# A change to a kernel

A Trainium2 kernel in raw Bass. Each change is traced through the code before it is run; then its result is given, and at the end why.

## The inputs

The reference program's inputs, by name, type and shape:

~~~text
x: float32 [16, 128, 512]
ctx_1024: float32 [16, 2048, 512]
L0_xattn_wq: float32 [512, 512]
L0_xattn_bq: float32 [512]
L0_xattn_wk: float32 [512, 512]
L0_xattn_bk: float32 [512]
L0_xattn_wv: float32 [512, 512]
L0_xattn_bv: float32 [512]
L0_xattn_wo: float32 [512, 512]
L0_xattn_bo: float32 [512]
L0_attn_in_proj_w: float32 [2048, 512]
L0_attn_conv_w: float32 [1024, 4]
L0_attn_conv_b: float32 [1024]
L0_attn_x_proj_w: float32 [64, 1024]
L0_attn_dt_proj_w: float32 [1024, 32]
L0_attn_dt_proj_b: float32 [1024]
L0_attn_A_log: float32 [1024, 16]
L0_attn_D: float32 [1024]
L0_attn_out_proj_w: float32 [512, 1024]
L0_attn_mlp_w1: float32 [2048, 512]
L0_attn_mlp_b1: float32 [2048]
L0_attn_mlp_w2: float32 [512, 2048]
L0_attn_mlp_b2: float32 [512]
L0_attn_norm1_w: float32 [512]
L0_ffn_cond: float32 [4, 2048, 256]
L0_ffn_mask: float32 [4, 2048]
L0_ffn_W_shared: float32 [512, 512]
L0_ffn_W_expert: float32 [512, 512]
L0_ffn_W_gate: float32 [512, 7]
L0_ffn_bias: float32 [512]
~~~

## The kernel

This version passes the check below. Parts that the changes do not touch are left out, as marked.

~~~python
from contextlib import ExitStack
import numpy as np
import concourse.bass as bass
from concourse import mybir
F32 = mybir.dt.float32
F32R = mybir.dt.float32r
ALU = mybir.AluOpType
ACT = mybir.ActivationFunctionType
AX = mybir.AxisListType
P = 128
LN_EPS = 1e-5
RMS_EPS = 1e-6
class Chain:
    def __init__(self, eng, sem):
        self.eng, self.sem, self.base, self.n = eng, sem, 0, 0
# ... lines 16 to 20 left out
        self.base, self.n = i * per_iteration + before, 0
    def leave(self, per_iteration, iterations, before):
        assert self.n == per_iteration, (self.n, per_iteration)
        self.base, self.n = 0, before + per_iteration * iterations
def cross_attention(nc, x, wq_t, bq, ctx_t, wk_t, wv_t, bk, bv, bo, q_dram, attn_dram, x_dram, heads, semaphores):
    batches, width, keys = ctx_t.shape
    chunks = width // P
# ... lines 28 to 43 left out
    group = 4
    q_steps = batches // group
    T = group * queries
    assert q_steps == 4 and x.shape == (batches, queries, width)
    with ExitStack() as ctx:
        def sb(name, shape, dt=F32):
            return ctx.enter_context(nc.sbuf_tensor(name, shape, dt))
        def sem(name):
            return semaphores.enter_context(nc.semaphore(name))
# ... lines 53 to 72 left out
        stats, moments = sb("q_stats", [P, group, 6]), sb("q_moments", [P, group, 2])
        rstd = sb("q_rstd", [P, group])
        bo_rows = sb("bo_rows", [P, width])
# ... lines 76 to 84 left out
        xn = prob_sums[:]
        scores = ctx.enter_context(nc.psum_tensor("scores", [P, BANKS, QW], F32))
        misc = scores[:, 0, :]
        turned_ps, q_ps = scores[:, 0:group, :], scores[:, group:group + 2, :]
# ... lines 89 to 91 left out
        wk_loaded, wv_loaded, bias_loaded = sem("a_wk_loaded"), sem("a_wv_loaded"), sem("a_bias_loaded")
# ... lines 93 to 102 left out
        summed, pv_done = sem("a_summed"), sem("pv_done")
# ... lines 104 to 109 left out
        xn_ready, turned = sem("q_xn_ready"), sem("q_turned")
# ... lines 111 to 117 stand in the diff
        q_v = q_dram.rearrange("(s b) p g t -> s p b g t", b=group)
# ... lines 119 to 126 left out
        def run_sync(sp):
# ... lines 128 to 138 left out
            for dst, src in ((bq_sb, bq), (bk_sb, bk), (bv_sb, bv)):
                sp.dma_start(dst[:], src).then_inc(bias_loaded, 16)
            sp.dma_start(v_sb[:, 0:chunks, :], wk_t.rearrange("(k p) o -> p k o", p=P)).then_inc(wk_loaded, 16)
# ... lines 142 to 148 stand in the diff
            sp.wait_ge(q_stored, 16)
# ... lines 150 to 186 left out
        def run_gpsimd(pool):
# ... lines 188 to 204 left out
            def add_bo(i):
                pool.wait_ge(x_tile_loaded, (i + 1) * 16)
                pool.tensor_tensor(x_tile, x_tile, bo_rows[:], ALU.add).then_inc(bo_added, 1)
            for i in range(q_steps):
# ... lines 209 to 215 stand in the diff
            with pool.Fori(1, batches) as i:
# ... lines 217 to 222 left out
        def run_scalar(act):
# ... lines 224 to 229 left out
            def take_queries(i, g):
                if g == 0 and i > 0:
                    act.wait_ge(q_stored, i * 16)
                act.wait_ge(product_ready, i * chunks + g + 1)
# ... lines 234 to 240 stand in the diff
                if i + 1 < q_steps:
# ... lines 242 to 277 left out
            def split_weights(n, loaded, hi, lo):
                dve.wait_ge(loaded, 16)
                raw = v_sb[:, n * chunks:(n + 1) * chunks, :]
                dve.tensor_copy(hi[:], raw).then_inc(weights_high, 1)
                dve.wait_ge(weights_high, n + 1)
                dve.tensor_tensor(lo[:], raw, hi[:].bitcast(F32), ALU.subtract).then_inc(weights_split, 1)
# ... lines 284 to 578 left out
def mamba(nc, x, attn_dram, wo_t, w_in_t, conv_w, conv_b, w_x_t, w_dt_t, dt_b, a_log, d_skip,
          w_out_t, norm_w, x1_dram, zm_dram, semaphores):
    batches, seq, width = x.shape
    inner = w_out_t.shape[0]
    taps = conv_w.shape[2]
    rank = w_dt_t.shape[0]
    states = a_log.shape[2]
    chunks, inner_chunks = width // P, inner // P
    group = 2
    steps = batches // group
    T = group * seq
    pairs = inner_chunks // 2
    SG = 2
    groups = states // SG
    units = groups * pairs
    rows = rank + 2 * states
# ... lines 595 to 601 left out
    POOL_LOW = (26, 31)
    POOL_DT_H0 = 30
    ACT_LOG1, ACT_SQUARES, ACT_XN, ACT_XN_T, ACT_SCALE, ACT_TAP, ACT_U = 1, 8, 7, 9, 13, (11, 12, 14, 16), 17
    ACT_Z, ACT_DBC, ACT_ABS, ACT_EXP = (18, 20, 26, 29), 19, (22, 25), (23, 28)
    ACT_ROUND, ACT_LOG0, ACT_GATE = (24, 30), 27, 4
# ... lines 607 to 613 stand in the diff
        def sb(name, shape, dt=F32):
            return ctx.enter_context(nc.sbuf_tensor(name, shape, dt))
        def psum(name, shape):
# ... lines 617 to 626 stand in the diff
        zeros = sb("b_zeros", [P, SG * 2 * group])
        stats, moments = sb("b_stats", [P, group, 6]), sb("b_moments", [P, group, 2])
        eps_ln, eps_rms = sb("b_eps_ln", [P, group]), sb("b_eps_rms", [P, group])
        minus_half = sb("b_minus_half", [P, group])
# ... lines 631 to 653 stand in the diff
        y_ps = psum("b_y", [P, 512])
        work = psum("b_work", [P, 3, 512])
# ... lines 656 to 664 left out
        z_product, z_taken = sem("b_z_product"), sem("b_z_taken")
        u_ready, gate_ready = sem("b_u_ready"), sem("b_gate_ready")
# ... lines 667 to 673 left out
        dt_ready, dt_u_ready = sem("b_dt_ready"), sem("b_dt_u_ready")
        decay_ready = sem("b_decay_ready")
        drive_ready = sem("b_drive_ready")
        scanned = sem("b_scanned")
        y_part, y_part_pool = sem("b_y_part"), sem("b_y_part_pool")
        summed = sem("b_summed")
        y_ready = sem("b_y_ready")
        out_ready, sum_ready = sem("b_out_ready"), sem("b_sum_ready")
# ... lines 682 to 687 left out
        x_v, x1_v, zm_v = (t.rearrange("(s b) t d -> s t b d", b=group) for t in (x, x1_dram, zm_dram))
# ... lines 689 to 704 left out
        def run_steps(eng, front, body, finish):
            front(0, 0)
            body(0, 0, True, False)
            for i in range(1, steps - 1):
# ... lines 709 to 715 stand in the diff
# ... lines 716 to 755 left out
            def body(i, par, first, last):
# ... lines 757 to 762 left out
                for g in range(groups - LATE_GROUPS, groups):
                    if not first:
                        wait_for_c_product(sp, i - 1, LAST_PAIR_AT + g)
# ... lines 766 to 771 stand in the diff
                if not last:
                    store_bc(j)
                    for g in range(groups - LATE_GROUPS):
# ... lines 775 to 787 stand in the diff
# ... lines 788 to 806 left out
            def weigh_out(t):
                pool.wait_ge(out_loaded, OUT_LOADED)
                pool.wait_ge(squared, (t + 1) * group)
                make_rstd(t, out_rstd, mean_sq[:], eps_rms, out_rstd_ready)
                pool.tensor_tensor(mix[:], mix[:], norm_sb[:].unsqueeze(1).to_broadcast([P, group, width]),
                                   ALU.mult).then_inc(weighted, 1)
# ... lines 813 to 838 left out
            def body(i, par, first, last):
                j = i + 1
                for m in range(units):
# ... lines 842 to 863 left out
                    if not last:
                        if m == POOL_RSTD:
                            norm_rstd(j)
                        if m in POOL_LOW:
                            rounding_error(j, POOL_LOW.index(m))
# ... lines 869 to 876 stand in the diff
                    act.wait_ge(sum_ready, t * group + b + 1)
                    act.activation(squares, mix[:, b, :], ACT.Square, scale=float(width) ** -0.5,
                                   accum_out=mean_sq[:, b:b + 1]).then_inc(squared, 1)
                    act.wait_ge(squared, t * group + b + 1)
            def scale_out(t):
                act.wait_ge(weighted, t + 1)
                for b in range(group):
                    ins = act.activation(mix[:, b, :], mix[:, b, :], ACT.Copy, scale=out_rstd[:, b:b + 1])
                ins.then_inc(zm_ready, 1)
# ... lines 886 to 905 left out
            def silu_u(j, par):
                for h in range(2):
                    act.wait_ge(x_taken, j * pairs + (h + 1) * (pairs // 2))
                    hc = slice(h * half, (h + 1) * half)
                    ins = act.activation(u[:, par, hc, :], u[:, par, hc, :], ACT.Silu)
# ... lines 911 to 921 stand in the diff
                    act.wait_ge(bc_stored, j * 16)
                act.copy(dt_low[0:rank, :], work[0:rank, 0, 0:T])
                act.copy(bc_rows[rank:rows, :], work[rank:rows, 0, 0:T]).then_inc(dbc_ready, 1)
# ... lines 925 to 963 left out
            def body(i, par, first, last):
                j = i + 1
                for m in range(units):
# ... lines 967 to 990 left out
                    else:
                        if m == ACT_SQUARES:
                            take_squares(i - 1)
# ... lines 994 to 999 stand in the diff
# ... lines 1000 to 1011 left out
                    if m in ACT_ROUND:
                        round_sum(j, ACT_ROUND.index(m))
                    if m == ACT_LOG0:
# ... lines 1015 to 1024 stand in the diff
            dve.sem_inc(y_ready, 1)
# ... lines 1026 to 1059 left out
            def end_pair(i, par, p):
# ... lines 1061 to 1068 stand in the diff
                if not last:
                    dve.wait_ge(dt_ready, t * 2 + 4)
                for b in range(group):
                    dve.wait_ge(out_ready, t * group + b + 1)
                    dve.tensor_tensor(mix[:, b, :], work[:, b, :], xn[:, par, b, :], ALU.add).then_inc(sum_ready, 1)
# ... lines 1074 to 1087 left out
            def body(i, par, first, last):
                j = i + 1
                chain.base, chain.n = (i + 1) * FRONT_LINKS, 0
                for m in range(units):
# ... lines 1092 to 1117 left out
                    if m in DVE_CONV:
# ... lines 1119 to 1128 stand in the diff
            pe.wait_ge(wo_loaded, WO_LOADED)
# ... lines 1130 to 1187 left out
            def project_out(i, par, p, last):
                pe.wait_ge(y_ready, i * pairs + p + 2)
                if p == 0:
                    pe.wait_ge(out_loaded, OUT_LOADED)
# ... lines 1192 to 1198 stand in the diff
            def front(j, par):
# ... lines 1200 to 1218 left out
            def body(i, par, first, last):
                j = i + 1
                for m in range(units):
# ... lines 1222 to 1235 left out
                    if not last:
# ... lines 1237 to 1246 left out
                        if m in PE_IN_Z:
# ... lines 1248 to 1258 stand in the diff
    chunks, hidden_chunks = width // P, hidden // P
    group = 2
    steps = batches // group
    T = group * P
    LOWEST = -3.4e38
    LAG = 3
    piece = 2
# ... lines 1266 to 1272 stand in the diff
            return ctx.enter_context(nc.sbuf_tensor(name, shape, dt))
# ... lines 1274 to 1317 stand in the diff
        h_hi_ready, h_lo_ready = sem("c_h_hi_ready"), sem("c_h_lo_ready")
        h_used = sem("c_h_used")
        zm_biased = sem("c_zm_biased")
        mix_ready, squared, rms_ready = sem("c_mix_ready"), sem("c_squared"), sem("c_rms")
# ... lines 1322 to 1324 left out
        w_s_loaded, w_s_high, w_s_split = sem("c_w_s_loaded"), sem("c_w_s_high"), sem("c_w_s_split")
        gate_ready, gate_taken = sem("c_gate_ready"), sem("c_gate_taken")
        logits_ready, exp_ready = sem("c_logits_ready"), sem("c_exp_ready")
# ... lines 1328 to 1366 stand in the diff
            def body(i, par, first, last):
                if first:
                    return
                if not last:
                    sp.wait_ge(mix_ready, i * group + group)
                    sp.dma_start(zm[:, 1 - par], zm_v[i + 1]).then_inc(zm_loaded, 16)
                sp.wait_ge(ffn_taken, i * group + 1)
                sp.dma_start(out_v[i - 1], out_sb[:]).then_inc(out_stored, 16)
                sp.wait_ge(out_stored, (i + 1) * 16)
                sp.dma_start(x1[:], x1_v[i]).then_inc(x1_loaded, 16)
            run_steps(sp, body)
# ... lines 1378 to 1386 stand in the diff
            pool.memset(minus_half[:], -0.5).then_inc(ready, 1)
            pool.memset(logits[:], LOWEST).then_inc(ready, 1)
# ... lines 1389 to 1403 stand in the diff
                pool.tensor_tensor(out[:], out[:], minus_half[:], ALU.pow).then_inc(done, 1)
            def body(t, par, first, last):
                pool.wait_ge(consts_loaded, CONSTS_LOADED)
# ... lines 1407 to 1412 stand in the diff
                make_rstd(t, rstd, moments[:, :, 1], eps_ln, rstd_ready)
# ... lines 1414 to 1421 stand in the diff
                    act.wait_ge(zm_turned, i * group + b + 1)
                    act.copy(zm_hi[:, :, b * P:(b + 1) * P],
                             turned_ps[:, b, :].rearrange("p (k t) -> p k t", t=P)).then_inc(zm_hi_ready, 1)
            def take_squares(t):
                for b in range(group):
                    act.wait_ge(mix_ready, t * group + b + 1 + group)
                    act.activation(squares, mix[:, b, :], ACT.Square, scale=float(width) ** -0.5,
                                   accum_out=mean_sq[:, b:b + 1]).then_inc(squared, 1)
                    act.wait_ge(squared, t * group + b + 1)
# ... lines 1431 to 1436 left out
            def exponentials(t):
                act.wait_ge(logits_ready, t + 1)
                for b in range(group):
                    ins = act.activation(exps[:, b, :], top[:, b, :], ACT.Exp, bias=neg_top[:, b:b + 1],
# ... lines 1441 to 1447 stand in the diff
                    act.wait_ge(h_lo_ready, i * hidden_chunks + m + 1)
# ... lines 1449 to 1454 stand in the diff
                    if m == ACT_XF:
# ... lines 1456 to 1460 left out
            run_steps(act, body)
# ... lines 1462 to 1484 stand in the diff
                    dve.tensor_copy(w_s_hi[:, 2 * n:2 * n + 2, :], w_s_raw[n]).then_inc(w_s_high, 1)
            def split_zm(i):
                for b in range(group):
                    cols = slice(b * P, (b + 1) * P)
                    dve.wait_ge(zm_hi_ready, i * group + b + 1)
                    dve.tensor_tensor(zm_lo[:, :, cols], turned_ps[:, b, :].rearrange("p (k t) -> p k t", t=P),
                                      zm_hi[:, :, cols].bitcast(F32), ALU.subtract).then_inc(zm_lo_ready, 1)
# ... lines 1492 to 1551 left out
            def finish(t, b):
                dve.wait_ge(ffn_ready, t * group + b + 1)
                chain(dve.scalar_tensor_tensor(out_sb[:, b, :], experts_ps[:, 1, :], token_weight[:, b:b + 1],
# ... lines 1555 to 1571 stand in the diff
# ... lines 1572 to 1580 left out
                    if m == DVE_WEIGHTS:
# ... lines 1582 to 1592 stand in the diff
            take_gate(steps - 1)
# ... lines 1594 to 1601 stand in the diff
                if waits:
# ... lines 1603 to 1621 left out
# ... lines 1622 to 1627 stand in the diff
# ... lines 1628 to 1656 left out
            def expert(t, b):
                for k in range(chunks):
                    ins = pe.matmul(experts_ps[:, 1, :], xf_t[:, k, b * P:(b + 1) * P], w_e[:, k, :],
# ... lines 1660 to 1665 stand in the diff
                    if m >= LAG:
# ... lines 1667 to 1683 left out
            gate(steps - 1)
# ... lines 1685 to 1690 stand in the diff
# ... lines 1691 to 1693 left out
    x1_dram = nc.dram_tensor("x1_scratch", (batches, seq, width), F32).ap()
    zm_dram = nc.dram_tensor("zm_scratch", (batches, seq, width), F32).ap()
    with ExitStack() as semaphores:
        attention = cross_attention(nc, i["x"], i["xattn_wq"], i["xattn_bq"], i["ctx"], i["xattn_wk"], i["xattn_wv"],
                                    i["xattn_bk"], i["xattn_bv"], i["xattn_bo"], q_dram, attn_dram, x_dram, 16,
                                    semaphores)
# ... lines 1700 to 1728 stand in the diff
# ... lines 1729 to 1755 left out
~~~

## The check

Each version is built for the chip and then run in the instruction-level simulator with its race detector on. The run must end, and the outputs must be finite and agree with the reference within bounds. A version can fail by a data race, a semaphore race, a deadlock, NaN or inf, wrong values, a read of memory that it has not written, or a refusal by the build. The simulator fills memory that was never written with NaN and refuses most reads of bytes that still belong to an earlier tile.

## Change 1, to the kernel above

~~~diff
--- before.py
+++ after.py
@@ -111,7 +111,7 @@
         xn_hi_ready, xn_lo_ready = sem("q_xn_hi_ready"), sem("q_xn_lo_ready")
         product_ready, q_ready = sem("q_product_ready"), sem("q_ready")
         q_stored = sem("q_stored")
-        bo_loaded, x_tile_loaded = sem("a_bo_loaded"), sem("a_x_tile_loaded")
+        x_tile_loaded = sem("a_x_tile_loaded")
         bo_added, x_stored = sem("a_bo_added"), sem("a_x_stored")
         ctx_v = ctx_t.rearrange("b (k p) s -> b p k s", p=P)
         x_v = x.rearrange("(s b) t d -> s t b d", b=group)
@@ -142,7 +142,7 @@
             sp.dma_start(v_sb[:, chunks:2 * chunks, :], wv_t.rearrange("(k p) o -> p k o", p=P)
                          ).then_inc(wv_loaded, 16)
             load_x(2)
-            sp.dma_start(bo_rows[:], bo.partition_broadcast(P)).then_inc(bo_loaded, 16)
+            sp.dma_start(bo_rows[:], bo.partition_broadcast(P)).then_inc(bias_loaded, 16)
             sp.wait_ge(xn_ready, 1)
             load_x(3)
             store_queries(0)
@@ -209,7 +209,7 @@
                 make_rstd(i)
             low_part(0, 0)
             low_part(1, 1)
-            pool.wait_ge(bo_loaded, 16)
+            pool.wait_ge(bias_loaded, 4 * 16)
             add_bo(0)
             for s in range(2, blocks):
                 low_part(s, s % 2)
@@ -234,7 +234,7 @@
                 act.activation(q_out[:, :, g, :], q_ps[:, g % 2, :].rearrange("p (b t) -> p b t", t=P),
                                ACT.Identity, bias=bq_sb[:, g:g + 1]).then_inc(q_ready, 1)
             high_queries(0)
-            act.wait_ge(bias_loaded, 3 * 16)
+            act.wait_ge(bias_loaded, 4 * 16)
             for i in range(q_steps):
                 take_queries(i, 0)
                 take_queries(i, 1)
@@ -607,7 +607,7 @@
     ACT_FIRST_Z = (0, 1, 2)
     DVE_SUM, DVE_X1, DVE_CONV = 5, (2, 4), (11, 12, 13, 15)
     LATE_GROUPS = 3
-    POOL_C, POOL_C_LAST = (10, 11, 12, 16, 19), (9, 12, 17, 20, 25, 28)
+    POOL_C, POOL_C_LAST = (10, 11, 12, 16, 19), (9, 12, 26, 28)
     C_BEHIND = 2
     bc_dram = nc.dram_tensor("bc_scratch", (steps, 2 * states, T), F32).ap()
     with ExitStack() as ctx:
@@ -617,10 +617,7 @@
             return ctx.enter_context(nc.psum_tensor(name, shape, F32))
         def sem(name):
             return semaphores.enter_context(nc.semaphore(name))
-        wo = sb("b_wo", [P, chunks, width])
-        w_in = sb("b_w_in", [P, chunks, 2 * inner])
-        w_x = sb("b_w_x", [P, inner_chunks, rows])
-        w_dt = sb("b_w_dt", [rank + 1, inner])
+        xn = sb("b_xn", [P, 2, group, width])
         conv_w_sb, conv_b_sb = sb("b_conv_w", [P, inner_chunks, taps]), sb("b_conv_b", [P, inner_chunks])
         a_neg, d_sb = sb("b_a", [P, inner_chunks, states]), sb("b_d", [P, inner_chunks])
         ident = sb("b_ident", [P, P])
@@ -631,23 +628,27 @@
         wait_taker = sb("b_wait_taker", [P, 1])
         shift_ln = sb("b_shift_ln", [P, group])
         rstd, out_rstd, mean_sq = sb("b_rstd", [P, group]), sb("b_out_rstd", [P, group]), sb("b_mean_sq", [P, group])
+        wo = sb("b_wo", [P, chunks, width])
+        w_in = sb("b_w_in", [P, chunks, 2 * inner])
+        w_x = sb("b_w_x", [P, inner_chunks, rows])
+        w_dt = sb("b_w_dt", [rank + 1, inner])
         dt_low = sb("b_dt_low", [rank + 1, T])
         attn = sb("b_attn", [P, group, chunks, P])
         x1 = sb("b_x1", [P, group, width])
-        xn = sb("b_xn", [P, 2, group, width])
         xn_t = sb("b_xn_t", [P, chunks, T])
         u = sb("b_u", [P, 2, inner_chunks, T])
-        gate = sb("b_gate", [P, 2, inner_chunks, T])
-        bc_rows = sb("b_bc_rows", [rows, T])
+        gate_even = sb("b_gate_even", [P, inner_chunks, T])
         dt = sb("b_dt", [P, 2, inner_chunks, T])
         dt_u = sb("b_dt_u", [P, inner_chunks, T])
         bc = sb("b_bc", [P, groups, 2, SG, T])
         drive = sb("b_drive", [P, 4, SG, 2, T])
+        bc_rows = sb("b_bc_rows", [rows, T])
         mix = sb("b_mix", [P, group, width])
+        norm_sb = sb("b_norm", [P, width])
         spare = sb("b_spare", [P, group * width])
         d_diag = sb("b_d_diag", [P, inner_chunks, P])
         w_out = sb("b_w_out", [P, inner_chunks, width])
-        norm_sb = sb("b_norm", [P, width])
+        gate = (gate_even, sb("b_gate_odd", [P, inner_chunks, T]))
         e_neg = (x1[:].rearrange("p b d -> p (b d)"), mix[:].rearrange("p b d -> p (b d)"))
         e_round = (attn[:].rearrange("p b g t -> p (b g t)"), spare[:])
         squares = spare[:, 0:width]
@@ -709,7 +710,7 @@
                 body(i, i % 2, False, False)
             body(steps - 1, 1, False, True)
             finish()
-        def run_sync(sp, store_last, wait_for_scores):
+        def run_sync(sp, store_last, wait_for_scores, load_first):
             sp.sem_inc(zm_stored, 32)
             sp.dma_start(attn[:], attn_v[0]).then_inc(attn_loaded, 16)
             wo_v = wo_t.rearrange("(k p) o -> p k o", p=P)
@@ -766,6 +767,11 @@
                     load_bc(i, g)
                 if not last:
                     store_x1(j)
+                else:
+                    sp.wait_ge(dt_ready, i * 2 + 1)
+                    sp.wait_ge(z_product, steps * pairs)
+                    load_first(lambda unit: sp.wait_ge(scanned, i * units + unit + 1),
+                               lambda unit: sp.wait_ge(summed, i * units + unit + 1 + 4))
                 if not first:
                     sp.wait_ge(zm_ready, i)
                     sp.dma_start(zm_v[i - 1], mix[:]).then_inc(zm_stored, 16)
@@ -775,13 +781,16 @@
                         wait_for_c_product(sp, i, LAST_PAIR_AT + g)
                         load_bc(j, g)
             def finish():
+                sp.wait_ge(summed, steps * units + 4)
+            run_steps(sp, front, body, finish)
+            def store_last_zm():
                 sp.wait_ge(zm_ready, steps)
                 sp.dma_start(zm_v[steps - 1], mix[:]).then_inc(zm_stored, 16)
                 sp.wait_ge(x1_stored, 16 * steps)
                 sp.wait_ge(zm_stored, 16 * (steps + 2))
-            run_steps(sp, front, body, finish)
+            return store_last_zm
         WO_LOADED, X_HALF_LOADED, Z_HALF_LOADED, LOADED, OUT_LOADED = (16 * n for n in (2, 2 + chunks, chunks, 5, 2))
-        def run_gpsimd(pool):
+        def run_gpsimd(pool, in_last_step):
             pool.memset(ident[:], 0.0).then_inc(ready, 1)
             pool.wait_ge(ready, 1)
             pool.affine_select(out=ident[:], in_=ident[:], compare_op=ALU.not_equal, fill=1.0, base=0,
@@ -869,8 +878,11 @@
                         if m == POOL_DT_H0:
                             make_dt(j, 1 - par, 0)
                             make_dt_u(j, 1 - par, 0)
-            run_steps(pool, front, body, lambda: weigh_out(steps - 1))
-        def run_scalar(act):
+                    else:
+                        in_last_step(m)
+            run_steps(pool, front, body, lambda: None)
+            return lambda: weigh_out(steps - 1)
+        def run_scalar(act, in_last_step):
             act.wait_ge(ready, 7)
             def take_squares(t):
                 for b in range(group):
@@ -911,11 +923,11 @@
                 ins.then_inc(u_ready, 1)
             def take_z(j, par, n):
                 act.wait_ge(z_product, j * pairs + n + 1)
-                act.copy(gate[:, par, 2 * n:2 * n + 2, :],
+                act.copy(gate[par][:, 2 * n:2 * n + 2, :],
                          work[:, z_bank(n), :].rearrange("p (c t) -> p c t", t=T)).then_inc(z_taken, 1)
             def silu_gate(j, par):
                 act.wait_ge(z_taken, (j + 1) * pairs)
-                act.activation(gate[:, par], gate[:, par], ACT.Silu).then_inc(gate_ready, 1)
+                act.activation(gate[par][:], gate[par][:], ACT.Silu).then_inc(gate_ready, 1)
             def take_dbc(j, first):
                 act.wait_ge(dbc_product, j + 1)
                 if not first:
@@ -994,6 +1006,7 @@
                         if m == ACT_SCALE:
                             scale_out(i - 1)
                     if last:
+                        in_last_step(m)
                         continue
                     if m == ACT_XN:
                         layernorm(j, 1 - par)
@@ -1015,10 +1028,8 @@
                         log(j, 0)
                     if m in ACT_Z:
                         take_z(j, 1 - par, ACT_Z.index(m))
-            def finish():
-                take_squares(steps - 1)
-                scale_out(steps - 1)
-            run_steps(act, front, body, finish)
+            run_steps(act, front, body, lambda: None)
+            return lambda: take_squares(steps - 1), lambda: scale_out(steps - 1)
         FRONT_LINKS = group + pairs * (taps - 2)
         def run_vector(dve, divide_last):
             chain = Chain(dve, dve_order)
@@ -1061,8 +1072,8 @@
                 dve.wait_ge(summed, i * units + (p + 1) * groups + 4)
                 dve.wait_ge(gate_ready, i + 1)
                 pair = slice(2 * p, 2 * p + 2)
-                dve.tensor_tensor(gate[:, par, pair, :], y_ps[:].rearrange("p (c t) -> p c t", t=T),
-                                  gate[:, par, pair, :], ALU.mult).then_inc(y_ready, 1)
+                dve.tensor_tensor(gate[par][:, pair, :], y_ps[:].rearrange("p (c t) -> p c t", t=T),
+                                  gate[par][:, pair, :], ALU.mult).then_inc(y_ready, 1)
             def add_input(t, par, last):
                 dve.wait_ge(zm_stored, t * 16 + 32)
                 dve.wait_ge(xn_ready, t + 1)
@@ -1119,10 +1130,8 @@
                         convolve(j, 1 - par, DVE_CONV.index(m))
                 if not last:
                     assert chain.n == FRONT_LINKS, chain.n
-            def finish():
-                end_pair(steps - 1, 1, pairs - 1)
-                add_input(steps - 1, 1, True)
-            run_steps(dve, front, body, finish)
+            run_steps(dve, front, body, lambda: end_pair(steps - 1, 1, pairs - 1))
+            return lambda: add_input(steps - 1, 1, True)
         def run_tensor(pe, values_last, attention_done):
             pe.sem_inc(summed, 4)
             pe.wait_ge(ready, 7)
@@ -1192,7 +1201,7 @@
                     pe.wait_ge(t_taken, (i + (1 if last else 2)) * 2)
                 for b in range(group):
                     for c in (2 * p, 2 * p + 1):
-                        ins = pe.matmul(work[:, b, :], gate[:, par, c, b * P:(b + 1) * P], w_out[:, c, :],
+                        ins = pe.matmul(work[:, b, :], gate[par][:, c, b * P:(b + 1) * P], w_out[:, c, :],
                                         start=(c == 0), stop=(c == inner_chunks - 1))
                     if p == pairs - 1:
                         ins.then_inc(out_ready, 1)
@@ -1248,11 +1257,12 @@
                             project_in_z(j, PE_IN_Z.index(m) // 2, PE_IN_Z.index(m) % 2)
                     if m in PE_OUT:
                         project_out(i, par, PE_OUT.index(m), last)
-            def finish():
-                project_out(steps - 1, 1, pairs - 1, True)
-            run_steps(pe, front, body, finish)
+            run_steps(pe, front, body, lambda: None)
+            def sum_added(eng):
+                eng.wait_ge(sum_ready, steps * group)
+            return lambda: project_out(steps - 1, 1, pairs - 1, True), sum_added
         return run_sync, run_gpsimd, run_scalar, run_vector, run_tensor
-def feed_forward(nc, x1_dram, zm_dram, w1_t, b1, w2_t, b2, norm_w, w_gate, w_shared_t, w_expert_t, bias, out):
+def feed_forward(nc, x1_dram, zm_dram, w1_t, b1, w2_t, b2, norm_w, w_gate, w_shared_t, w_expert_t, bias, out, semaphores):
     batches, _, width = x1_dram.shape
     hidden = w2_t.shape[0]
     gates = w_gate.shape[1]
@@ -1266,7 +1276,8 @@
     pieces = hidden_chunks // piece
     assert gates == 7 and steps % 2 == 0
     PE_TURN, PE_GATE, PE_SHARED, PE_EXPERT = 6, 8, (9, 12), (11, 13)
-    ACT_SQUARES, ACT_XF, ACT_EXP = 1, 7, 10
+    ACT_SQUARES, ACT_XF, ACT_EXP, ACT_SCALE = 1, 7, 10, 2
+    ACT_HIGH, POOL_LOW, LATE = (8, 9, 10, 11, 12, 13, 14, 15), (14, 17, 20, 23), 25
     DVE_ADD, DVE_X2, DVE_XF, DVE_GATE, DVE_WEIGHTS, DVE_OUT = 0, 3, 5, 9, 11, (11, 14)
     with ExitStack() as ctx:
         def sb(name, shape, dt=F32):
@@ -1274,44 +1285,50 @@
         def psum(name, shape):
             return ctx.enter_context(nc.psum_tensor(name, shape, F32))
         def sem(name):
-            return ctx.enter_context(nc.semaphore(name))
-        w1_hi, w1_lo = sb("c_w1_hi", [P, chunks, hidden], F32R), sb("c_w1_lo", [P, chunks, hidden], F32R)
-        w2_hi, w2_lo = sb("c_w2_hi", [P, hidden_chunks, width], F32R), sb("c_w2_lo", [P, hidden_chunks, width], F32R)
-        w_s_hi, w_s_lo = sb("c_w_s_hi", [P, chunks, width], F32R), sb("c_w_s_lo", [P, chunks, width], F32R)
-        w_e = sb("c_w_e", [P, chunks, width])
+            return semaphores.enter_context(nc.semaphore(name))
+        mix = sb("c_mix", [P, group, width])
+        b2_sb, norm_sb, bias_sb = sb("c_b2", [P, width]), sb("c_norm", [P, width]), sb("c_bias", [P, width])
         w_g = sb("c_w_g", [P, chunks, gates])
-        b1_sb = sb("c_b1", [P, hidden_chunks])
-        b2_sb, norm_sb, bias_sb = sb("c_b2", [P, width]), sb("c_norm", [P, width]), sb("c_bias", [P, width])
+        mean_sq = sb("c_mean_sq", [P, group])
+        rms_rstd, rstd = sb("c_rms_rstd", [P, group]), sb("c_rstd", [P, group])
+        stats, moments = sb("c_stats", [P, group, 6]), sb("c_moments", [P, group, 2])
+        top = sb("c_top", [P, group, 8])
+        neg_top, exps, exp_sum = sb("c_neg_top", [P, group]), sb("c_exps", [P, group, 8]), sb("c_exp_sum", [P, group])
+        two, two_sum, token_weight = sb("c_two", [P, group, 2]), sb("c_two_sum", [P, group]), sb("c_tw", [P, group])
+        wait_taker = sb("c_wait_taker", [P, 1])
+        w1_hi = sb("c_w1_hi", [P, chunks, hidden], F32R)
+        with nc.sbuf_tensor("c_w1_raw", [P, chunks, hidden], F32) as w1_raw:
+            pass
+        w1_lo = sb("c_w1_lo", [P, chunks, hidden], F32R)
         ident = sb("c_ident", [P, P])
         eps_ln, eps_rms = sb("c_eps_ln", [P, group]), sb("c_eps_rms", [P, group])
         minus_half = sb("c_minus_half", [P, group])
-        wait_taker = sb("c_wait_taker", [P, 1])
+        logits, b1_sb = sb("c_logits", [P, group, 8]), sb("c_b1", [P, hidden_chunks])
         zm = sb("c_zm", [P, 2, group, width])
         zm_hi, zm_lo = sb("c_zm_hi", [P, chunks, T], F32R), sb("c_zm_lo", [P, chunks, T], F32R)
+        w2_hi = sb("c_w2_hi", [P, hidden_chunks, width], F32R)
+        with nc.sbuf_tensor("c_w2_raw", [P, hidden_chunks, width], F32) as w2_raw:
+            pass
+        w2_lo = sb("c_w2_lo", [P, hidden_chunks, width], F32R)
+        w_s_hi, w_s_lo = sb("c_w_s_hi", [P, chunks, width], F32R), sb("c_w_s_lo", [P, chunks, width], F32R)
+        w_e = sb("c_w_e", [P, chunks, width])
         xf_t = sb("c_xf_t", [P, chunks, T])
         xf_hi, xf_lo = sb("c_xf_hi", [P, chunks, T], F32R), sb("c_xf_lo", [P, chunks, T], F32R)
         h, h_hi, h_lo = sb("c_h", [P, 4, T]), sb("c_h_hi", [P, 4, T], F32R), sb("c_h_lo", [P, 4, T], F32R)
-        mix = sb("c_mix", [P, group, width])
         xf = sb("c_xf", [P, group, width])
         out_sb = x1 = xf
-        squares, mean_sq = xf_t[:, 0:2, :].rearrange("p k t -> p (k t)"), sb("c_mean_sq", [P, group])
-        rms_rstd, rstd = sb("c_rms_rstd", [P, group]), sb("c_rstd", [P, group])
-        stats, moments = sb("c_stats", [P, group, 6]), sb("c_moments", [P, group, 2])
-        logits, top = sb("c_logits", [P, group, 8]), sb("c_top", [P, group, 8])
-        neg_top, exps, exp_sum = sb("c_neg_top", [P, group]), sb("c_exps", [P, group, 8]), sb("c_exp_sum", [P, group])
-        two, two_sum, token_weight = sb("c_two", [P, group, 2]), sb("c_two_sum", [P, group]), sb("c_tw", [P, group])
-        w1_raw = tuple(t.rearrange("p b (k o) -> p (b k) o", o=piece * P) for t in (mix[:], xf[:]))
-        w2_raw = (xf_t[:].rearrange("p (m k) t -> p m (k t)", m=piece), zm[:, 1])
-        w_s_raw = (mix[:], w2_raw[0])
+        squares = xf_t[:, 0:2, :].rearrange("p k t -> p (k t)")
+        w_s_raw = (mix[:], xf_t[:].rearrange("p (m k) t -> p m (k t)", m=piece))
+        acc = psum("c_acc", [P, group, 512])
+        experts_ps = psum("c_experts_ps", [P, 2, 512])
+        turned_ps = psum("c_turned_ps", [P, group, 512])
         ring = psum("c_ring", [P, 2, 512])
-        acc = psum("c_acc", [P, group, 512])
-        turned_ps = psum("c_turned_ps", [P, group, 512])
-        experts_ps = psum("c_experts_ps", [P, 2, 512])
         ready = sem("c_ready")
         zm_loaded, x1_loaded = sem("c_zm_loaded"), sem("c_x1_loaded")
         w1_loaded = (sem("c_w1_even_loaded"), sem("c_w1_odd_loaded"))
         w2_loaded = (sem("c_w2_even_loaded"), sem("c_w2_odd_loaded"))
         consts_loaded, experts_loaded = sem("c_consts_loaded"), sem("c_experts_loaded")
+        b1_loaded, w1_high = sem("c_b1_loaded"), sem("c_w1_high")
         w1_split, w2_high, w2_split = sem("c_w1_split"), sem("c_w2_high"), sem("c_w2_split")
         zm_turned, zm_hi_ready, zm_lo_ready = sem("c_zm_turned"), sem("c_zm_hi_ready"), sem("c_zm_lo_ready")
         h_product, h_ready = sem("c_h_product"), sem("c_h_ready")
@@ -1328,39 +1345,59 @@
         ffn_ready, ffn_taken = sem("c_ffn_ready"), sem("c_ffn_taken")
         out_stored = sem("c_out_stored")
         dve_order = sem("c_dve_order")
-        block = ctx.enter_context(nc.Block())
         x1_v, zm_v, out_v = (t.rearrange("(s b) t d -> s t b d", b=group) for t in (x1_dram, zm_dram, out))
         def run_steps(eng, body):
             body(0, 0, True, False)
             for i in range(1, steps - 1):
                 body(i, i % 2, False, False)
             body(steps - 1, 1, False, True)
-        @block.sync
-        def _(sp):
+        w1_v = w1_t.rearrange("(k p) o -> p k o", p=P)
+        w2_v = w2_t.rearrange("(m p) o -> p m o", p=P)
+        def piece_cols(n):
+            return slice(n * piece * P, (n + 1) * piece * P)
+        def piece_rows(n):
+            return slice(n * piece, (n + 1) * piece)
+        def load_w2(sp, n):
+            sp.dma_start(w2_raw[:, piece_rows(n), :], w2_v[:, piece_rows(n), :]).then_inc(w2_loaded[n % 2], 16)
+        def load_first(sp, wait_for_scan, wait_for_sum):
+            for n in range(pieces):
+                wait_for_scan(1 + n)
+                if n >= 2:
+                    sp.wait_ge(w1_loaded[n % 2], n // 2 * 16)
+                sp.dma_start(w1_raw[:, :, piece_cols(n)], w1_v[:, :, piece_cols(n)]).then_inc(w1_loaded[n % 2], 16)
+            wait_for_sum(LATE)
+            sp.dma_start(b1_sb[:], b1).then_inc(b1_loaded, 16)
+            sp.dma_start(zm[:, 0], zm_v[0]).then_inc(zm_loaded, 16)
+            sp.wait_ge(zm_loaded, 16)
+            sp.dma_start(zm[:, 1], zm_v[1]).then_inc(zm_loaded, 16)
+        def high_w1(act, m):
+            if m in ACT_HIGH:
+                n = ACT_HIGH.index(m)
+                act.wait_ge(w1_loaded[n % 2], (n // 2 + 1) * 16)
+                act.copy(w1_hi[:, :, piece_cols(n)], w1_raw[:, :, piece_cols(n)]).then_inc(w1_high, 1)
+        def low_w1(pool, n):
+            cols = piece_cols(n)
+            pool.wait_ge(w1_high, n + 1)
+            pool.tensor_tensor(w1_lo[:, :, cols], w1_raw[:, :, cols], w1_hi[:, :, cols].bitcast(F32),
+                               ALU.subtract).then_inc(w1_split, 1)
+        def first_low_w1(pool, m):
+            if m in POOL_LOW:
+                low_w1(pool, POOL_LOW.index(m))
+        def run_sync(sp, store_last_zm):
             sp.sem_inc(out_stored, 16)
-            w1_v = w1_t.rearrange("(k p) o -> p k o", p=P)
-            w2_v = w2_t.rearrange("(m p) o -> p m o", p=P)
-            sp.dma_start(zm[:, 0], zm_v[0]).then_inc(zm_loaded, 16)
-            for n in range(pieces):
-                if n >= 2:
-                    sp.wait_ge(w1_split, n - 1)
-                sp.dma_start(w1_raw[n % 2], w1_v[:, :, n * piece * P:(n + 1) * piece * P]
-                             ).then_inc(w1_loaded[n % 2], 16)
-                if n >= 2:
-                    sp.wait_ge(w2_split, n - 1)
-                sp.dma_start(w2_raw[n % 2], w2_v[:, n * piece:(n + 1) * piece, :]).then_inc(w2_loaded[n % 2], 16)
-                if n == 1:
-                    for dst, src in ((b1_sb[:], b1), (b2_sb[:], b2.partition_broadcast(P)),
-                                     (norm_sb[:], norm_w.partition_broadcast(P)),
-                                     (bias_sb[:], bias.partition_broadcast(P))):
-                        sp.dma_start(dst, src).then_inc(consts_loaded, 16)
-            sp.wait_ge(w2_split, pieces)
+            for n in range(2):
+                load_w2(sp, n)
+            for n in range(2, pieces):
+                sp.wait_ge(w2_split, n - 1)
+                load_w2(sp, n)
+            store_last_zm()
+            for dst, src in ((b2_sb[:], b2.partition_broadcast(P)), (norm_sb[:], norm_w.partition_broadcast(P)),
+                             (bias_sb[:], bias.partition_broadcast(P))):
+                sp.dma_start(dst, src).then_inc(consts_loaded, 16)
             w_s_v = w_shared_t.rearrange("(k p) o -> p k o", p=P)
             for n in range(2):
                 sp.dma_start(w_s_raw[n], w_s_v[:, 2 * n:2 * n + 2, :]).then_inc(w_s_loaded, 16)
             sp.dma_start(x1[:], x1_v[0]).then_inc(x1_loaded, 16)
-            sp.wait_ge(zm_loaded, 16)
-            sp.dma_start(zm[:, 1], zm_v[1]).then_inc(zm_loaded, 16)
             for dst, src in ((w_g[:], w_gate.rearrange("(k p) o -> p k o", p=P)),
                              (w_e[:], w_expert_t.rearrange("(k p) o -> p k o", p=P))):
                 sp.dma_start(dst, src).then_inc(experts_loaded, 16)
@@ -1378,9 +1415,8 @@
             sp.wait_ge(ffn_taken, steps * group + 1)
             sp.dma_start(out_v[steps - 1], out_sb[:]).then_inc(out_stored, 16)
             sp.wait_ge(out_stored, 16 * (steps + 1))
-        CONSTS_LOADED, EXPERTS_LOADED = 4 * 16, 2 * 16
-        @block.gpsimd
-        def _(pool):
+        CONSTS_LOADED, EXPERTS_LOADED = 3 * 16, 2 * 16
+        def run_gpsimd(pool, weigh_last):
             pool.memset(ident[:], 0.0).then_inc(ready, 1)
             pool.memset(eps_ln[:], LN_EPS).then_inc(ready, 1)
             pool.memset(eps_rms[:], RMS_EPS).then_inc(ready, 1)
@@ -1389,15 +1425,23 @@
             pool.wait_ge(ready, 5)
             pool.affine_select(out=ident[:], in_=ident[:], compare_op=ALU.not_equal, fill=1.0, base=0,
                                pattern=[[-1, P]], channel_multiplier=1).then_inc(ready, 1)
-            for n in range(pieces):
-                rows = slice(n * piece, (n + 1) * piece)
+            for n in range(len(POOL_LOW), pieces):
+                low_w1(pool, n)
+            def low_w2(n):
+                rows = piece_rows(n)
                 pool.wait_ge(w2_high, n + 1)
-                pool.tensor_tensor(w2_lo[:, rows, :], w2_raw[n % 2], w2_hi[:, rows, :].bitcast(F32),
+                pool.tensor_tensor(w2_lo[:, rows, :], w2_raw[:, rows, :], w2_hi[:, rows, :].bitcast(F32),
                                    ALU.subtract).then_inc(w2_split, 1)
-            pool.wait_ge(w_s_high, 2)
-            for n in range(2):
-                pool.tensor_tensor(w_s_lo[:, 2 * n:2 * n + 2, :], w_s_raw[n],
-                                   w_s_hi[:, 2 * n:2 * n + 2, :].bitcast(F32), ALU.subtract).then_inc(w_s_split, 1)
+            low_w2(0)
+            low_w2(1)
+            weigh_last()
+            for n in range(2, pieces):
+                low_w2(n)
+            def low_shared():
+                pool.wait_ge(w_s_high, 2)
+                for n in range(2):
+                    pool.tensor_tensor(w_s_lo[:, 2 * n:2 * n + 2, :], w_s_raw[n],
+                                       w_s_hi[:, 2 * n:2 * n + 2, :].bitcast(F32), ALU.subtract).then_inc(w_s_split, 1)
             def make_rstd(n, out, variance, eps, done):
                 pool.tensor_tensor(out[:], variance, eps[:], ALU.add).then_inc(done, 1)
                 pool.wait_ge(done, n * 2 + 1)
@@ -1407,6 +1451,8 @@
                 pool.wait_ge(zm_turned, (t + 1) * group)
                 pool.tensor_tensor(zm[:, par], zm[:, par], b2_sb[:].unsqueeze(1).to_broadcast([P, group, width]),
                                    ALU.add).then_inc(zm_biased, 1)
+                if first:
+                    low_shared()
                 pool.wait_ge(squared, (t + 1) * group)
                 make_rstd(t, rms_rstd, mean_sq[:], eps_rms, rms_ready)
                 pool.wait_ge(moments_ready, t + 1)
@@ -1414,8 +1460,7 @@
                 pool.wait_ge(xf_t_ready, (t + 1) * group)
                 pool.tensor_tensor(xf_lo[:], xf_t[:], xf_hi[:].bitcast(F32), ALU.subtract).then_inc(xf_lo_ready, 1)
             run_steps(pool, body)
-        @block.scalar
-        def _(act):
+        def run_scalar(act, take_last_squares, scale_last):
             act.sem_inc(h_ready, 2)
             def take_zm(i):
                 for b in range(group):
@@ -1441,7 +1486,8 @@
                                          accum_out=exp_sum[:, b:b + 1])
                 ins.then_inc(exp_ready, 1)
             take_zm(0)
-            act.wait_ge(consts_loaded, CONSTS_LOADED)
+            take_last_squares()
+            act.wait_ge(b1_loaded, 16)
             def body(i, par, first, last):
                 for m in range(hidden_chunks):
                     act.wait_ge(h_product, i * hidden_chunks + m + 1)
@@ -1449,6 +1495,8 @@
                     act.activation(h[:, m % 4, :], ring[:, m % 2, 0:T], ACT.Gelu,
                                    bias=b1_sb[:, m:m + 1]).then_inc(h_ready, 1)
                     if first:
+                        if m == ACT_SCALE:
+                            scale_last()
                         continue
                     if m == ACT_SQUARES:
                         take_squares(i - 1)
@@ -1462,23 +1510,16 @@
             take_squares(steps - 1)
             take_xf(steps - 1)
             exponentials(steps - 1)
-        @block.vector
-        def _(dve):
+        def run_vector(dve, add_last_input):
             chain = Chain(dve, dve_order)
             dve.sem_inc(h_lo_ready, 4)
             dve.sem_inc(mix_ready, group)
             dve.sem_inc(ffn_taken, 1)
             dve.wait_ge(ready, 6)
             TAIL_LINKS = group + 10
-            def split_weights(n):
-                cols, rows = slice(n * piece * P, (n + 1) * piece * P), slice(n * piece, (n + 1) * piece)
-                turn = (n // 2 + 1) * 16
-                dve.wait_ge(w1_loaded[n % 2], turn)
-                chain(dve.tensor_copy(w1_hi[:, :, cols], w1_raw[n % 2]))
-                dve.tensor_tensor(w1_lo[:, :, cols], w1_raw[n % 2], w1_hi[:, :, cols].bitcast(F32),
-                                  ALU.subtract).then_inc(w1_split, 1)
-                dve.wait_ge(w2_loaded[n % 2], turn)
-                dve.tensor_copy(w2_hi[:, rows, :], w2_raw[n % 2]).then_inc(w2_high, 1)
+            def high_w2(n):
+                dve.wait_ge(w2_loaded[n % 2], (n // 2 + 1) * 16)
+                dve.tensor_copy(w2_hi[:, piece_rows(n), :], w2_raw[:, piece_rows(n), :]).then_inc(w2_high, 1)
             def high_shared():
                 dve.wait_ge(w_s_loaded, 2 * 16)
                 for n in range(2):
@@ -1555,17 +1596,18 @@
                                                mix[:, b, :], ALU.mult, ALU.add))
                 dve.tensor_tensor(out_sb[:, b, :], out_sb[:, b, :], experts_ps[:, 0, :], ALU.add
                                   ).then_inc(ffn_taken, 1)
+            split_zm(0)
+            add_last_input()
             for n in range(2):
-                split_weights(n)
-            split_zm(0)
+                high_w2(n)
             def body(i, par, first, last):
                 if not first:
-                    chain.base, chain.n = (i - 1) * TAIL_LINKS + pieces, 0
+                    chain.base, chain.n = (i - 1) * TAIL_LINKS, 0
                 for m in range(hidden_chunks):
                     split_h(i, m)
                     if first:
                         if m % piece == 0 and m // piece + 2 < pieces:
-                            split_weights(m // piece + 2)
+                            high_w2(m // piece + 2)
                         if m == hidden_chunks - 1:
                             high_shared()
                         continue
@@ -1582,11 +1624,11 @@
                         weigh(i - 1)
                     if m in DVE_OUT:
                         finish(i - 1, DVE_OUT.index(m))
-                assert chain.n == (pieces if first else TAIL_LINKS), chain.n
+                assert chain.n == (0 if first else TAIL_LINKS), chain.n
                 if not last:
                     split_zm(i + 1)
             run_steps(dve, body)
-            chain.base, chain.n = (steps - 1) * TAIL_LINKS + pieces, 0
+            chain.base, chain.n = (steps - 1) * TAIL_LINKS, 0
             add_mlp(steps - 1, 1)
             make_x2(steps - 1)
             make_xf(steps - 1)
@@ -1594,8 +1636,7 @@
             weigh(steps - 1)
             for b in range(group):
                 finish(steps - 1, b)
-        @block.tensor
-        def _(pe):
+        def run_tensor(pe, project_last_out, sum_added):
             pe.sem_inc(h_used, 4)
             pe.wait_ge(ready, 6)
             def turn_zm(i, par, waits):
@@ -1622,6 +1663,8 @@
             def second_product(i, m, first):
                 if m == 0:
                     pe.wait_ge(mix_ready, i * group + group)
+                    if first:
+                        sum_added(pe)
                 if first and m % piece == 0:
                     pe.wait_ge(w2_split, m // piece + 1)
                 pe.wait_ge(h_lo_ready, i * hidden_chunks + m + 1 + 4)
@@ -1660,6 +1703,7 @@
                                     start=(k == 0), stop=(k == chunks - 1))
                 ins.then_inc(ffn_ready, 1)
             turn_zm(0, 0, False)
+            project_last_out()
             def body(i, par, first, last):
                 for m in range(hidden_chunks):
                     first_product(i, m, first)
@@ -1685,6 +1729,8 @@
             for b in range(group):
                 shared(steps - 1, b)
                 expert(steps - 1, b)
+        early = load_first, first_low_w1, high_w1
+        return early, (run_sync, run_gpsimd, run_scalar, run_vector, run_tensor)
 def perceiver_layer(nc, i, out):
     batches, seq, width = i["x"].shape
     heads_shape = (batches, P, width // P, seq)
@@ -1700,29 +1746,36 @@
         state_space = mamba(nc, x_dram, attn_dram, i["xattn_wo"], i["in_proj_w"], i["conv_w"], i["conv_b"],
                             i["x_proj_w"], i["dt_proj_w"], i["dt_proj_b"], i["A_log"], i["D"], i["out_proj_w"],
                             i["norm1_w"], x1_dram, zm_dram, semaphores)
+        (load_first, first_low_w1, high_w1), mlp = feed_forward(
+            nc, x1_dram, zm_dram, i["mlp_w1"], i["mlp_b1"], i["mlp_w2"], i["mlp_b2"], i["norm1_w"], i["W_gate"],
+            i["W_shared"], i["W_expert"], i["bias"], out, semaphores)
         block = semaphores.enter_context(nc.Block())
         @block.sync
         def _(sp):
             store_last, wait_for_scores = attention[0](sp)
-            state_space[0](sp, store_last, wait_for_scores)
+            store_last_zm = state_space[0](sp, store_last, wait_for_scores,
+                                           lambda *waits: load_first(sp, *waits))
+            mlp[0](sp, store_last_zm)
         @block.gpsimd
         def _(pool):
             attention[1](pool)
-            state_space[1](pool)
+            weigh_last = state_space[1](pool, lambda m: first_low_w1(pool, m))
+            mlp[1](pool, weigh_last)
         @block.scalar
         def _(act):
             attention[2](act)
-            state_space[2](act)
+            take_last_squares, scale_last = state_space[2](act, lambda m: high_w1(act, m))
+            mlp[2](act, take_last_squares, scale_last)
         @block.vector
         def _(dve):
             divide_last = attention[3](dve)
-            state_space[3](dve, divide_last)
+            add_last_input = state_space[3](dve, divide_last)
+            mlp[3](dve, add_last_input)
         @block.tensor
         def _(pe):
             values_last, attention_done = attention[4](pe)
-            state_space[4](pe, values_last, attention_done)
-    feed_forward(nc, x1_dram, zm_dram, i["mlp_w1"], i["mlp_b1"], i["mlp_w2"], i["mlp_b2"], i["norm1_w"],
-                 i["W_gate"], i["W_shared"], i["W_expert"], i["bias"], out)
+            project_last_out, sum_added = state_space[4](pe, values_last, attention_done)
+            mlp[4](pe, project_last_out, sum_added)
 def kernel(**inputs):
     import concourse.bacc as bacc
     from concourse.bass_utils import run_bass_kernel_spmd
~~~

### Trace

1. Hunks in order.
   - 111/142/209/234: `bo_loaded` is dropped; the bo DMA now counts on `bias_loaded`, and Pool and Act wait for 4*16.
   - 607: `POOL_C_LAST` goes from six entries to four.
   - 617/631: mamba's SBUF order changes; `gate` becomes a tuple.
   - 709-787: Sync gets `load_first` in the last step; `finish` waits `summed`; the last zm store is returned as a callable.
   - 869-1257: Pool, Act, Vector and Tensor return their tails; Act and Pool call `in_last_step(m)`.
   - 1266-1328: the feed-forward SBUF and PSUM order changes; `w1_raw`/`w2_raw` are freed at once; semaphores move to the shared stack.
   - 1345-1690: the feed-forward block becomes five functions interleaved with mamba's tails.
   - 1746: one Block holds all three parts.

2. `bias_loaded`. Three DMAs plus bo give 64. Both printed waits ask for 64, the full total, so partial completions cannot satisfy them. The bo DMA precedes `sp.wait_ge(xn_ready, 1)`. Does `load_x(2)` wait on something behind Act's wait? Its body is left out. No printed line makes such a cycle.

3. Shapes. 512-wide PSUM tiles suggest width 512, chunks 4. Eight `ACT_HIGH` entries fit pieces = 8, hidden 2048. Taking inner 1024, 16 states, seq 128 and rank 32: T = 256, pairs 4, groups 8, units 32. Steps = 8 if batches = 16, as `q_steps == 4` requires.

4. Feed-forward layout in bytes, small tensors rounded to 32: mix 0-4096, three rows to 10240, smalls to 10880, `w1_hi` to 43648, `w1_raw`/`w1_lo` to 76416, ident/eps/logits/b1 to 77152, zm to 85344, zm_hi/zm_lo to 93536, `w2_hi` to 126304, `w2_lo` to 159072, w_s to 175456, w_e to 183648, xf_t/xf_hi/xf_lo to 195936, h trio to 208224, xf to 212320. The limit is about 212992. Is there growth? Every persistent tensor was in the old list, and each raw tile is the size of the low tile that follows it. The total is unchanged apart from padding.

5. Mamba layout: xn 0-8192, smalls to about 9792, wo to 17984, w_in to 50752, w_x to 52800, w_dt to 56896, dt_low to 57920, attn to 62016, x1 to 66112, xn_t to 70208, u to 86592, gate_even to 94784, dt to 111168, dt_u to 119360, bc to 152128, drive to 168512, bc_rows, mix from 169536, norm, spare, d_diag, w_out 183872-200256, gate_odd to 208448.

6. Early w1 writes. `w1_hi` covers wo and w_in; `w1_raw` covers the w_in tail, w_x, w_dt, dt_low, attn, x1, xn_t and u[:,0] up to 76416. Could PE still read w_in or xn_t? `sp.wait_ge(z_product, steps * pairs)` = 32 is the last z product. The Trainium skill says matmuls complete in program order, so earlier PE reads are done too. x1 and attn are `e_neg[0]` and `e_round[0]`; `dt_ready` ≥ i*2+1 = 15 closes half 0 of step 7. Half 1 uses mix and spare, outside the range. Its dt product reads w_dt, but `ACT_ABS` = (22, 25) takes both halves before `ACT_Z`'s last at 29, consistent with that product preceding the last z product.

7. u[:,0] in step 6's last pair: `wait_for_scan(1)` asks `scanned` ≥ 7*32+2. Drive has four slots and `summed` starts at 4, so unit 1 of step 7 appears to need step 6's unit 29 summed, past a product at that pair's start. The drive wait itself is left out.

8. w1 semaphores. n=0 and n=1 use separate semaphores; n=2 waits 16 on even, n=7 waits 48 on odd. Act waits 16, 16, 32 and so on to 64. One DMA per semaphore is in flight, so the skill's warning about shared DMA semaphores is met. Pool m=14 needs Act m=8; Pool m=23 needs Act m=11; Act m=15 needs load 7, released by scan unit 8. No cycle shows.

9. In-place split: `w1_lo` shares `w1_raw`'s bytes. Pool waits `w1_high` ≥ n+1, so Act has read the piece; the subtraction has equal element positions in and out. The w2 piece is likewise read by DVE before `low_w2`. Handles used after their scope closes are also how mamba's functions use theirs.

10. zm at 77152-85344 covers most of u[:,1], live in step 7. `wait_for_sum(25)` is `summed` ≥ 7*32+26+4, so units 0-25 are summed. Pair 3 starts at unit 24, so a skip product at its start is complete. That product's exact unit is left out. zm_dram rows 0 and 1 landed long before: `add_input(5)` waits `zm_stored` ≥ 112, meaning rows through 4. The second zm load follows `sp.wait_ge(zm_loaded, 16)`.

11. Store of zm row 6 now follows `load_first`. `add_last_input` waits `zm_stored` ≥ 7*16+32 = 144, supplied by that store. `load_first` waits on scans and unit 25, none behind row 6. Closed.

12. Tails. PE: `turn_zm(0)`, then `project_last_out` with `y_ready` ≥ 33, reachable from the initial 1 plus 32. Vector: `split_zm(0)`, `add_last_input`, high_w2 0 and 1. Act: take_zm, squares after `sum_ready`, then Gelu; `scale_last` at m=2. Pool: low_w1 4-7, low_w2 0 and 1, `weigh_last`, the rest. Sync's load 7 waits `w2_split` ≥ 6, produced from high_w2(5) at DVE m=6, after Act m=2 and without needing Sync's later work. DVE m=15 waits w_s, loaded after `zm_ready`, supplied at Act m=2. No cycle.

13. Later overlays. w2 lands on bc and drive, after `summed` ≥ 8*32+4 on Sync. h and h_hi/h_lo land on w_out and gate_odd; their first producers follow `h_product`, issued after the last projection on PE. b2 and norm rows overlay xn[:,1], and bias_sb overlays mamba's rstd and eps; all load after `store_last_zm`. `w_s_lo` over mix follows `w_s_loaded`, hence the full `zm_stored` wait. zm_hi/zm_lo over gate_even follow `zm_turned`, behind step 6's projection on PE.

14. PSUM. y is bank 0 and work banks 1-3. acc is 0-1, experts 2-3, turned 4-5, ring 6-7. Could the first second_product hit bank 1 while DVE adds `work[:, b]`? `sum_added` waits `sum_ready` ≥ 16, after both adds; `end_pair` precedes them on DVE. Turned and ring stay off banks 0-3, and banks 4-7 have no mamba reader among the printed last-step lines.

15. Chain: `pieces` links vanish from both base and assertion, so step 1 starts at 0 and step 0 ends at 0. `gate[par][:]` replaces every printed use of the old form. `POOL_C_LAST`'s uses are left out; four distinct positions remain below 32.

16. Semaphores are now all live together. The skill gives 256 per core; the printed names are well under that, though the total cannot be formed.

17. Forecast: no fault is established. The riskiest access is the zm load over u[:,1], closed by `wait_for_sum(LATE)`; next is w1 over mamba's weights, closed by the `z_product` and `dt_ready` waits. Remaining risk lies in the left-out positions of the skip product and the C products. A pass is expected.

Verdict before the run: it passes the check (chance of passing: 73 in 100).

### Result

The version failed with a data race.

~~~text
RaceCondition: Single-core race (core 0)
WRITE(c_mix) without proper synchronization with prior op READ(c_mix) which is Pool instruction #557, but this WRITE is only synchronized with Pool instructions through #556.
Prior Instruction I-1690 :  PL TensorTensor wait:S[c_w_s_high]>=2 out=[dt.float32r@c_w_s_lo_set:[[2048, 128], [1, 1024]]] in=[dt.float32@c_mix_set:[[1024, 128], [1, 1024]], dt.float32@c_w_s_hi_set:[[2048, 128], [1, 1024]]] op=AluOpType.subtract  update:S[c_w_s_split]++1
Current Instruction I-7949 : DVE TensorTensor wait:S[c_zm_biased]>=1 out=[dt.float32@c_mix_set:[[1024, 128], [1, 512]]] in=[dt.float32@c_acc_set:[[1024, 128], [1, 512]], dt.float32@c_zm_set:[[2048, 128], [1, 512]]] op=AluOpType.add  update:S[c_mix_ready]++1
~~~

## Trying a fix

The message pairs the Pool read of `c_mix` (I-1690, #557, the first subtraction of `low_shared`) with the DVE write I-7949, which waits only for `zm_biased` >= 1. In `body(0)` Pool issues the bias add that increments `zm_biased` first and `low_shared()` second, so that increment covers Pool only through #556. The change set this off by moving the two subtractions from before `run_steps` to behind the bias add. `w_s_raw[0]` is `mix[:]`. The second subtraction reads `xf_t`, which `squares` overwrites once `mix_ready` has counted that DVE add: the same gap one instruction on. The repair tried here finishes both raw reads before DVE is released. Calling `low_shared()` ahead of the bias add restores this for both with no new wait, and keeps the call inside the first step.

~~~diff
--- before.py
+++ after.py
@@ -1450,8 +1450,8 @@
                 pool.wait_ge(consts_loaded, CONSTS_LOADED)
                 pool.wait_ge(zm_turned, (t + 1) * group)
+                if first:
+                    low_shared()
                 pool.tensor_tensor(zm[:, par], zm[:, par], b2_sb[:].unsqueeze(1).to_broadcast([P, group, width]),
                                    ALU.add).then_inc(zm_biased, 1)
-                if first:
-                    low_shared()
                 pool.wait_ge(squared, (t + 1) * group)
                 make_rstd(t, rms_rstd, mean_sq[:], eps_rms, rms_ready)
~~~

`zm_biased` = 1 now comes from a Pool instruction behind both subtractions, so the DVE write and, through `mix_ready`, the `squares` writes are ordered after them. The new risk is a cycle: Pool waits for `w_s_high` >= 2 before the bias add. DVE supplies it at m=15 of step 0, while its failing add likely belongs to step 1, and the old order had this dependence too. Counts and space are unchanged. A later fault, hidden until now, weighs more. Chance of passing: 88 in 100.

The patched version passed the check.

The run confirms that the race is gone and that the extra wait before `zm_biased` closes no cycle; it was not run on a chip. The patch cures the fault. It gives up one part of the change: on Pool the first bias add no longer runs ahead of `low_shared()`. Another place is DVE: `dve.wait_ge(w_s_split, 2)` behind `high_shared()` in the first step would keep the new Pool order; that version was not run. The pair over `xf_t` had no run of its own.

## Why change 1 failed

The rule is the message's: a write must be ordered after every earlier read of the same bytes. An increment attached to an earlier instruction of the reading engine does not supply that order.

In the passing kernel the subtractions preceded `run_steps(pool, body)`, so every bias add came behind them on Pool.

A run on a chip could go wrong: the Trainium skill's architecture overview calls unsynchronised access by independent engines a real hazard. If DVE wrote first, `w_s_lo` would be built from MLP sums. How often timing would lose is not run.

The trace in hindsight. Step 13 went wrong by omission. It followed the overlays up to the load ("all load after `store_last_zm`") and dealt with `w_s_lo` over mamba's mix, but never followed `w_s_raw[0]`, which is the feed-forward's own `mix[:]`, to its last reader and next writer. Step 12 listed Pool's tail as "low_w2 0 and 1, `weigh_last`, the rest", hiding where `low_shared` had gone.

The printed lines invited the question: the old loop and the new call stand on opposite sides of an increment, and `mix_ready` shows `mix` being rewritten for step 0's tail. DVE's wait on that increment is confirmed by the message; its helper is not printed.

Step 17's "no fault is established" falls with it, and its list of risks leaves out the two raw tiles of `w_s_raw`.

The second pair, over `xf_t`, was not named by the message and likely raced too (not run alone); the patched version orders it as well. The sums in steps 4, 8, 10 and 11 recount correctly.

To carry over. When a change moves a read of an aliased staging buffer past a semaphore increment on its engine, list the next writers of those bytes and check which increment each waits for; one issued before the read no longer covers it.
